# A change to a kernel

A Trainium2 kernel in raw Bass. Each change is traced through the code before it is run; then its result is given, and at the end why.

## The inputs

From the reference program:

~~~python
kernel_name = 'mk_gnn_resnorm_d2_gnn_r64_f189a7'
~~~

The reference program's inputs, by name, type and shape:

~~~text
x: float32 [50000, 256]
src: int32 [12500]
dst: int32 [12500]
edge_attr_256: float32 [12500, 256]
edge_attr_256_n2: float32 [12500, 256]
edge_type_2: int32 [12500]
L0_gnn_W_pre: float32 [256, 256]
L0_gnn_b_pre: float32 [256]
L0_gnn_W1: float32 [256, 256]
L0_gnn_b1: float32 [256]
L0_gnn_g1: float32 [256]
L0_gnn_be1: float32 [256]
L0_gnn_W2: float32 [256, 256]
L0_gnn_b2: float32 [256]
L0_gnn_g2: float32 [256]
L0_gnn_be2: float32 [256]
L1_gnn_W_rel: float32 [2, 256, 256]
L1_gnn_b_rel: float32 [2, 256]
L1_gnn_W_ih: float32 [1024, 256]
L1_gnn_b_ih: float32 [1024]
L1_gnn_b_hh: float32 [1024]
L1_gnn_W1: float32 [128, 256]
L1_gnn_b1: float32 [128]
L1_gnn_W2: float32 [128, 128]
L1_gnn_b2: float32 [128]
L1_gnn_W3: float32 [256, 128]
L1_gnn_b3: float32 [256]
~~~

## The kernel

This version passes the check below. Parts that the changes do not touch are left out, as marked.

~~~python
from dataclasses import dataclass
from contextlib import ExitStack, contextmanager
import numpy as np
import concourse.bass as bass
from concourse import mybir
F32 = mybir.dt.float32
F32R = mybir.dt.float32r
I32 = mybir.dt.int32
U8 = mybir.dt.uint8
ALU = mybir.AluOpType
ACT = mybir.ActivationFunctionType
P = 128
F = 256
FP = 260
C = F // P
J = 4
HELD, KEPT = 4, 17
# ... lines 18 to 22 left out
B = J * P
# ... lines 24 to 29 left out
class Shapes:
    def __init__(self, nodes, edges):
# ... lines 32 to 34 left out
        self.last_node = nodes - B
        self.dup = (self.NB * B - nodes) // J
        self.ET = -(-edges // P)
        self.EB = -(-self.ET // J)
# ... lines 39 to 85 left out
class FirstStage:
    turned: object
# ... lines 88 to 91 left out
def edges0(nc, A, K, S, c, used, block):
    def sb(name, shape, dt=F32):
        return c.enter_context(nc.sbuf_tensor(name, shape, dt))
    def sem(name):
        used.append(nc.alloc_semaphore(name))
        return used[-1]
    edge = K.ring[:, 0:3].rearrange("p n (j f) -> p n j f", j=J)
    attr, msg, e_l, bases, cont, e_h, small = K.shared_first
    raw_w0 = msg[:].rearrange("p a c e -> p (a c e)")[:, 0:3 * C * F].rearrange("p (n c o) -> p n c o", n=3, c=C)
    spare = K.sums[:, S.TC - 5 * J:S.TC].rearrange("p t f -> p (t f)")
    raw_rel = spare[:, 0:2 * C * F].rearrange("p (r c o) -> p r c o", r=2, c=C)
# ... lines 103 to 106 left out
    tiles = small[:, 9 * P:9 * P + 6 * S.TC].rearrange("p (n t) -> p n t", n=6)
    dst_i, nxt_i, slot = (tiles[:, n].bitcast(I32) for n in range(3))
# ... lines 109 to 117 left out
    slot_f, differs, pick = (tiles[:, n] for n in range(3, 6))
    gate = sb("gate", [P, GATES, C])
    cell, cell_t, hid = sb("cell", [P, C]), sb("cell_t", [P, C]), sb("hid", [P, C])
# ... lines 121 to 135 left out
    turned, added, hi_done, lo_done, u_done, gelu_done = (
# ... lines 137 to 140 left out
    EB = S.EB
    SIDE = 6
    @block.sync
    def _(sp):
# ... lines 145 to 173 left out
        sp.dma_start(b3[:], A["M_b3"].rearrange("(a f) -> a f", a=1).to_broadcast([P, F])).then_inc(wm_full, 16)
# ... lines 175 to 193 left out
    def _(pool):
        bound = pool.to_reg(S.N - 1)
        def gather(k):
            if k >= 3:
                pool.wait_ge(turned, k - 2)
            for j in range(J):
                t = k * J + j
                pool.indirect_dma_start(
                    out=edge[:, k % 3, j], out_offset=None, in_=A["x"],
                    in_offset=bass.IndirectOffsetOnAxis(ap=K.src[:, t:t + 1], axis=0),
                    bounds_check=bound, oob_is_err=False).then_inc(edge_full[k % 3], 16)
        pool.memset(K.ident[:], 0.0).then_inc(zeroed, 1)
        pool.wait_ge(zeroed, 1)
        pool.affine_select(out=K.ident[:], in_=K.ident[:], compare_op=ALU.not_equal, fill=1.0, base=0,
# ... lines 208 to 219 left out
    def _(pe):
        def turn(k):
            pe.wait_ge(edge_full[k % 3], 64 * (k // 3 + 1))
            if k >= 2:
                pe.wait_ge(added, k - 1)
            for cc in range(C):
                for j in range(J):
                    last = pe.transpose(pT[k % 2][:, cc, j * P:(j + 1) * P], edge[:, k % 3, j, cc * P:(cc + 1) * P],
                                        K.ident[:])
            last.then_inc(turned, 1)
        def dense(k):
# ... lines 231 to 233 left out
            for oc in range(C):
                for ic in range(C):
                    cols = slice(oc * P, (oc + 1) * P)
# ... lines 237 to 239 left out
        def back(k):
# ... lines 241 to 243 left out
            for j in range(J):
                for cc in range(C):
                    last = pe.transpose(pS[:, j, cc * P:(cc + 1) * P], msg[:, k % 3, cc, j * P:(j + 1) * P], K.ident[:])
            last.then_inc(backed, 1)
        def base_mlp(n):
# ... lines 249 to 254 left out
            elif n == 1:
                last = pe.matmul(pS[:, 0, 0:4], raw_m[:, M2 - M1], a1[:], start=True, stop=True)
            elif n == 2:
# ... lines 258 to 260 left out
            elif n == 3:
# ... lines 262 to 276 left out
        turn(0)
        turn(1)
        pe.wait_ge(w0_split, 2)
        for k in range(EB + 1):
            if k + 2 < EB:
                turn(k + 2)
# ... lines 283 to 291 left out
    def _(act):
# ... lines 293 to 295 left out
        def hi(k):
# ... lines 297 to 299 left out
            act.activation(e_h[:], attr[:, k % 4], ACT.Copy).then_inc(hi_done, 1)
# ... lines 301 to 309 left out
        def keep(k):
            act.wait_ge(backed, k + 1)
            act.activation(K.sums[:, k * J:(k + 1) * J], pS[:], ACT.Copy).then_inc(kept, 1)
# ... lines 313 to 336 left out
    def _(dve):
# ... lines 338 to 344 left out
        def add(k):
            dve.wait_ge(turned, k + 1)
            dve.wait_ge(attr_full[k % 4], 16 * (k // 4 + 1))
            dve.tensor_tensor(out=attr[:, k % 4], in0=pT[k % 2][:], in1=attr[:, k % 4], op=ALU.add).then_inc(added, 1)
        def lo(k):
            dve.wait_ge(hi_done, k + 1)
            dve.tensor_tensor(out=e_l[:], in0=attr[:, k % 4], in1=e_h[:].bitcast(F32),
                              op=ALU.subtract).then_inc(lo_done, 1)
        def message(k):
            dve.wait_ge(bases_full[k % 3], 16 * (k // 3 + 1))
            dve.wait_ge(gelu_done, k + 1)
            dve.tensor_tensor(out=msg[:, k % 3], in0=msg[:, k % 3], in1=bases[:, k % 3], op=ALU.mult).then_inc(msg_done, 1)
        def sums(k):
# ... lines 358 to 362 left out
            for cc in range(C):
                start = msg[:, (k - 1) % 3, cc, B - 1:B] if k else 0.0
                last = dve.tensor_tensor_scan(msg[:, k % 3, cc], cont[:, k * B:(k + 1) * B], msg[:, k % 3, cc], start,
                                              ALU.mult, ALU.add)
            last.then_inc(scanned, 1)
        def base_row():
            then(dve.memset(hid4[:], 0.0))
            dve.wait_ge(gates_on, 3)
            dve.tensor_tensor(out=cell[:], in0=gate[:, 0], in1=gate[:, 1], op=ALU.mult).then_inc(cell_done, 1)
            dve.wait_ge(gates_on, 4)
            then(dve.tensor_tensor(out=hid[:], in0=gate[:, 2], in1=cell_t[:], op=ALU.mult))
            dve.tensor_copy(hid4[:], hid[:].rearrange("p (c o) -> p c o", o=1).to_broadcast([P, C, 4])).then_inc(side_ready, 1)
# ... lines 375 to 380 left out
        def third_mlp():
# ... lines 382 to 384 left out
            for oc in range(C):
                last = dve.tensor_scalar(out=base4[:, oc], in0=pS[:, 1, oc * 4:(oc + 1) * 4], scalar1=K.b3_col[:, oc:oc + 1],
                                         scalar2=base_mv[:, 0:1], op0=ALU.add, op1=ALU.subtract)
            last.then_inc(side_ready, 1)
        def shifted_biases():
            moved = pS[:, 0, 0:2 * C * 4].rearrange("p (n o) -> p n o", o=4)[:, :, 0]
            then(dve.tensor_tensor(out=K.minus_rel_b[:], in0=moved, in1=K.rel_b, op=ALU.subtract))
            for r in range(2):
                for n in (r, r + 2):
                    last = dve.tensor_scalar(out=b4[:, :, n], in0=K.minus_rel_b[:, r * C:(r + 1) * C], scalar1=-1.0,
                                             scalar2=None, op0=ALU.mult)
            last.then_inc(side_ready, 1)
        def message_biases():
            through = pS[:, 0, 0:2 * C * 4].rearrange("p (r c o) -> p r c o", r=2, o=4)
            dve.tensor_tensor(out=K.shift[:], in0=b3[:], in1=K.base[:], op=ALU.subtract)
            dve.tensor_tensor(out=second_bias[:], in0=through[:, 1, :, 1], in1=K.rel_b[:, C:2 * C], op=ALU.add)
            then(dve.tensor_tensor(out=K.msg_b[:], in0=through[:, 0, :, 0], in1=K.rel_b[:, 0:C], op=ALU.add))
            dve.tensor_tensor(out=K.msg_db[:], in0=second_bias[:], in1=K.msg_b[:], op=ALU.subtract).then_inc(side_ready, 1)
# ... lines 403 to 407 left out
        dve.tensor_tensor(out=K.w0_l[:], in0=raw_w0, in1=K.w0_h[:].bitcast(F32), op=ALU.subtract).then_inc(w0_split, 1)
# ... lines 409 to 426 left out
        then(dve.tensor_tensor(out=pick[:], in0=K.dst_f[:], in1=slot_f[:], op=ALU.subtract))
        then(dve.tensor_tensor(out=pick[:], in0=pick[:], in1=differs[:], op=ALU.mult))
        dve.tensor_tensor(out=K.target[:], in0=pick[:], in1=slot_f[:], op=ALU.add)
        then(dve.tensor_scalar(out=late[:], in0=first_i[0:1, 1:S.early_tiles + 1], scalar1=float(S.first_pieces * S.piece),
                               scalar2=16.0 * (EB - S.first_pieces), op0=ALU.is_ge, op1=ALU.mult))
# ... lines 432 to 436 left out
        then(dve.tensor_scalar(out=begin[:], in0=begin_i[:], scalar1=float(S.last_node), scalar2=None, op0=ALU.min))
# ... lines 438 to 441 left out
        for k in range(EB):
# ... lines 443 to 446 left out
            message(k)
# ... lines 448 to 453 left out
    return FirstStage(turned, added, lo_done, kept, need_done)
def node_rows(t, S):
    full = t[0:(S.NB - 1) * B, :].rearrange("(n p j) f -> n p (j f)", p=P, j=J)
    def at(k):
        if isinstance(k, int) and k == S.NB - 1:
            return t[S.last_node:S.N, :].rearrange("(p j) f -> p (j f)", j=J)
# ... lines 460 to 465 left out
def bn_coefficients(sem, sb, K, which, stats, coef, name, rows_before):
# ... lines 467 to 469 left out
    step, var_ready, rstd_ready, ready = (sem(f"{name}_step"), sem(f"{name}_var_ready"), sem(f"{name}_rstd_ready"),
                                          sem(f"{name}_ready"))
    b, g, be = (K.bn[:, 3 * which + n] for n in range(3))
    def on_vector_part(dve, n):
        done = 2 * n
        first, end = (PARTS[n - 1] - 1 if n else 0), PARTS[n]
        for cc in range(C):
            last = dve.bn_aggr(part[:, n, cc], stats[:, cc, first:end].rearrange("p n s -> p (n s)"))
        last.then_inc(third, 1)
        dve.wait_ge(third, done + 1)
        half = rows_before(end) / 2.0
        for m in range(2):
            to = stats[:, :, end - 1, 3 * m:3 * m + 3]
            dve.memset(to[:, :, 0:1], half)
            dve.tensor_copy(to[:, :, 1:2], part[:, n, :, 0:1])
            last = dve.tensor_scalar(out=to[:, :, 2:3], in0=part[:, n, :, 1:2], scalar1=half, scalar2=None, op0=ALU.mult)
        last.then_inc(third, 1)
    def on_vector(dve):
        dve.wait_ge(third, 2 * len(PARTS))
        for cc in range(C):
# ... lines 490 to 495 left out
        dve.tensor_tensor(out=tmp[:, 1], in0=b, in1=tmp[:, 0], op=ALU.subtract)
        dve.wait_ge(rstd_ready, 1)
        dve.tensor_tensor(out=coef[:, 0], in0=g, in1=rstd[:], op=ALU.mult).then_inc(step, 1)
        dve.wait_ge(step, 3)
        dve.tensor_tensor(out=tmp[:, 0], in0=tmp[:, 1], in1=coef[:, 0], op=ALU.mult).then_inc(step, 1)
        dve.wait_ge(step, 4)
        dve.tensor_tensor(out=coef[:, 1], in0=tmp[:, 0], in1=be, op=ALU.add).then_inc(ready, 1)
# ... lines 503 to 505 left out
    return ready, on_vector_part, on_vector, on_pool
def scatter_tile(pool, A, K, t, done, bound):
    pool.indirect_dma_start(
        out=A["y"], out_offset=bass.IndirectOffsetOnAxis(ap=K.target[:, t:t + 1], axis=0),
        in_=K.sums[:, t], in_offset=None, compute_op=ALU.add,
        bounds_check=bound, oob_is_err=False).then_inc(done[t % 4], 16)
def scatter_one(pool, A, K, S, t, done, bound):
# ... lines 513 to 516 left out
    elif t == S.early_tiles:
        pool.wait_ge(K.copied, 16 * S.EB)
    scatter_tile(pool, A, K, t, done, bound)
# ... lines 520 to 529 left out
def dense12(nc, A, K, S, c, used, block, first):
    def sb(name, shape, dt=F32):
        return c.enter_context(nc.sbuf_tensor("d_" + name, shape, dt))
    def sem(name):
        used.append(nc.alloc_semaphore("d_" + name))
        return used[-1]
# ... lines 536 to 549 left out
    turned, relu_done, hi_done, lo_done, product, stats_done, h_done = (
        sem("turned"), sem("relu"), sem("hi"), sem("lo"), sem("product"), sem("stats"), sem("h_done"))
    hi2_scalar, hi2_vector, hi2_pool = sem("hi2_scalar"), sem("hi2_vector"), sem("hi2_pool")
    half_relu, half_hi, half_lo = sem("half_relu"), sem("half_hi"), sem("half_lo")
# ... lines 554 to 573 left out
    def wait_part(engine, g):
        if g >= NB + 3:
            engine.wait_ge(product, g - 2)
        elif g == NB + 2:
# ... lines 578 to 584 left out
    def kept_at(n):
        raw_wl, free = K.shared_sums[5].rearrange("p b o -> p (b o)"), K.shared_sums[6][:, FREE_USED:]
        for space, size in ((held, HELD), (K.shared_sums[0], 4), (raw_wl, KEPT_WEIGHTS), (free, KEPT_FREE)):
            if n < size:
                return space[:, n] if len(space.shape) == 3 else space[:, n * C * B:(n + 1) * C * B]
# ... lines 590 to 599 left out
    def _(sp):
        rows = node_rows(A["y"], S)
        def load(n):
            g = loads[n]
            layer, k = passes[g]
            if n < 4:
                sp.wait_ge(first.turned, S.EB)
            elif layer2(loads[n - 4]):
                sp.wait_ge(relu_done, loads[n - 4] - NB + 1)
            else:
                sp.wait_ge(turned, loads[n - 4] + 1)
# ... lines 611 to 633 left out
    def _(pool):
        bound = pool.to_reg(S.N - 1)
        def take_back(t):
            pool.wait_ge(halved, t // J + 1)
            passed = pool.value_load(K.passed[0:1, t:t + 1], min_val=1, max_val=NB)
            pool.wait_ge(turned, passed)
# ... lines 640 to 664 left out
    def _(pe):
        def turn(g):
            pe.wait_ge(full[g % 4], 16 * (g // 4 + 1))
            pe.wait_ge(*((lo_done, g - 1) if g >= 2 else (first.added, S.EB)))
            for cc in range(C):
                for j in range(J):
                    at = j * F + cc * P
                    last = pe.transpose(pT[g % 2][:, cc, j * P:(j + 1) * P], ring[:, g % 4, at:at + P], K.ident[:])
            last.then_inc(turned, 1)
        def multiply(g):
# ... lines 675 to 679 left out
            elif g < NB + 2:
                pe.wait_ge(h_done, g - 1)
            elif g >= NB + 4:
                pe.wait_ge(h_done, g - 3)
            high, low = parts_of(g)
            if g == NB:
                for ic in range(C):
                    pe.wait_ge(*((lo_done, g + 1) if ic == C - 1 else (half_lo, 1)))
                    for oc in range(C):
                        cols = slice(oc * P, (oc + 1) * P)
                        last = mm3(pe, bank(g)[:, oc], (K.w0_h[:, w, ic, cols], K.w0_l[:, w, ic, cols]),
                                   (high[:, ic], low[:, ic]), ic == 0, ic == C - 1)
                last.then_inc(product, 1)
                return
            for oc in range(C):
                for ic in range(C):
                    cols = slice(oc * P, (oc + 1) * P)
                    last = mm3(pe, bank(g)[:, oc], (K.w0_h[:, w, ic, cols], K.w0_l[:, w, ic, cols]),
                               (high[:, ic], low[:, ic]), ic == 0, ic == C - 1)
            last.then_inc(product, 1)
        turn(0)
        for g in range(2 * NB):
            if not layer2(g + 1):
                turn(g + 1)
            multiply(g)
    @block.scalar
    def _(act):
        for n in range(S.first_pieces + 5, S.EB):
            copy_piece(act, A, K, S, n)
        def hi(g):
            act.wait_ge(turned, g + 1)
            act.wait_ge(*((product, g - 1) if g >= 2 else (first.lo_done, S.EB)))
            act.activation(part_h[:, g % 2], pT[g % 2][:], ACT.Copy).then_inc(hi_done, 1)
        def relu(g):
# ... lines 714 to 717 left out
            for cc in range(C):
                last = act.activation(r[:, g % 2, cc], source(g)[:, cc * B:(cc + 1) * B], ACT.Relu,
                                      bias=coef[:, 1, cc:cc + 1], scale=coef[:, 0, cc:cc + 1])
# ... lines 721 to 723 left out
        def hi2(g):
            if hi_on_scalar(g):
                act.wait_ge(relu_done, g - NB + 1)
                wait_part(act, g)
                act.activation(parts_of(g)[0], r[:, g % 2], ACT.Copy).then_inc(hi2_scalar, 1)
        def out(g):
# ... lines 730 to 742 left out
            act.activation(target(g).rearrange("p (c n) -> p c n", c=C), bank(g)[:], ACT.Copy).then_inc(h_done, 1)
        def halve(n):
            act.wait_ge(K.landed, min((n + 1) * J, ET))
            piece = K.sums[:, n * J:(n + 1) * J]
            act.activation(piece, piece, ACT.Copy, scale=-0.5).then_inc(halved, 1)
# ... lines 748 to 768 left out
    def _(dve):
        def lo(g):
            dve.wait_ge(hi_done, g + 1)
            dve.tensor_tensor(out=part_l[:, g % 2], in0=pT[g % 2][:], in1=part_h[:, g % 2].bitcast(F32),
                              op=ALU.subtract).then_inc(lo_done, 1)
        def first_parts(g):
            high, low = parts_of(g)
            wait_part(dve, g)
            for cc in range(C):
                final = cc == C - 1
                dve.wait_ge(relu_done if final else half_relu, 1)
                dve.tensor_copy(high[:, cc], r[:, g % 2, cc]).then_inc(hi2_vector if final else half_hi, 1)
                dve.wait_ge(hi2_vector if final else half_hi, 1)
                dve.tensor_tensor(out=low[:, cc], in0=r[:, g % 2, cc], in1=high[:, cc].bitcast(F32),
                                  op=ALU.subtract).then_inc(lo_done if final else half_lo, 1)
        def parts(g):
# ... lines 785 to 788 left out
            elif hi_on_pool(g):
# ... lines 790 to 795 left out
            high, low = parts_of(g)
            dve.tensor_tensor(out=low, in0=r[:, g % 2], in1=high.bitcast(F32), op=ALU.subtract).then_inc(lo_done, 1)
# ... lines 798 to 828 left out
def dense3(nc, A, K, S, c, used, block, second):
    def sb(name, shape, dt=F32):
        return c.enter_context(nc.sbuf_tensor(name, shape, dt))
    def sem(name):
        used.append(nc.alloc_semaphore(name))
        return used[-1]
# ... lines 835 to 848 left out
    def real(k):
        return 0 <= k < NB
# ... lines 851 to 853 left out
    def _(sp):
# ... lines 855 to 862 left out
        def store(k):
            sp.wait_ge(o_done, k + 1)
            sp.wait_ge(root_kept, k + 1)
            some = slice(S.dup if order[k] == NB - 1 else 0, P)
# ... lines 867 to 883 left out
    def _(pe):
        pe.wait_ge(twice_done, 1)
        for k in range(NB):
# ... lines 887 to 891 left out
            for two in range(J // 2):
                pe.matmul(pN[k % 4][:, 2 * two:2 * two + 2].rearrange("p j f -> p (j f)"), twice[:],
                          y[:, k % 4, two * 2 * F:(two + 1) * 2 * F], start=True, stop=False)
            pe.wait_ge(relu_done, k + 1)
            for j in range(J):
                for cc in range(C):
                    last = pe.matmul(pN[k % 4][:, j, cc * P:(cc + 1) * P], r[:, k % 4, cc, j * P:(j + 1) * P], K.ident[:],
# ... lines 899 to 901 left out
    def _(act):
        def relu(k):
# ... lines 904 to 910 left out
            for cc in range(C):
                last = act.activation(r[:, k % 4, cc], block_k[:, cc * B:(cc + 1) * B], ACT.Relu,
                                      bias=K.coef2[:, 1, cc:cc + 1], scale=K.coef2[:, 0, cc:cc + 1])
            last.then_inc(relu_done, 1)
        def normed(k):
# ... lines 916 to 920 left out
            for j in range(J):
                last = act.activation(o[:, k % 4, j, 0:F], u[:, k % 3, j], ACT.Identity, bias=nb[:, n, j:j + 1],
                                      scale=rs[:, n, J + j:J + j + 1])
# ... lines 924 to 932 left out
    def _(pool):
        pool.tensor_scalar(out=twice[:], in0=K.ident[:], scalar1=2.0, scalar2=None, op0=ALU.mult).then_inc(twice_done, 1)
        second.coef_pool(pool)
        pool.memset(o[:, :, :, F:FP], 0.0).then_inc(pads_clear, 1)
        pool.wait_ge(pads_clear, 1)
        for n in range(-3, NB - 1):
            a, b, at = n + 3, n + 1, n % 4
            now = slice(0 if real(a) else J, 2 * J if real(b) else J)
# ... lines 941 to 948 left out
            pool.tensor_scalar(out=v[:, at, now], in0=st[:, at, now, 2], scalar1=1.0 / F, scalar2=EPS,
                               op0=ALU.mult, op1=ALU.add).then_inc(v_done, 1)
            if real(b):
                pool.tensor_scalar(out=nm[:, at], in0=st[:, at, J:2 * J, 1], scalar1=-1.0, scalar2=None, op0=ALU.mult)
# ... lines 953 to 955 left out
            if real(b):
                pool.tensor_tensor(out=nb[:, at], in0=nm[:, at], in1=rs[:, at, J:2 * J], op=ALU.mult).then_inc(nb_done, 1)
                if b >= 4:
                    pool.wait_ge(o_out[b % 4], 16 * (b // 4))
                pool.tensor_tensor(out=o[:, b % 4, :, F], in0=v[:, at, J:2 * J], in1=rs[:, at, J:2 * J],
                                   op=ALU.mult).then_inc(root_kept, 1)
    @block.vector
    def _(dve):
# ... lines 964 to 973 left out
        def second(k):
# ... lines 975 to 977 left out
            for j in range(J):
                last = dve.scalar_tensor_tensor(out=u[:, k % 3, j], in0=pN[k % 4][:, j], scalar=rs[:, (k - 3) % 4, j:j + 1],
                                                in1=K.base[:], op0=ALU.mult, op1=ALU.add)
# ... lines 981 to 992 left out
        dve.tensor_tensor(out=K.wl_l[:], in0=raw_wl[:], in1=K.wl_h[:].bitcast(F32), op=ALU.subtract)
def edges1(nc, A, K, S):
    with ExitStack() as c:
        used = c.enter_context(stage_semaphores(nc))
        def sb(name, shape, dt=F32):
            return c.enter_context(nc.sbuf_tensor(name, shape, dt))
        def sem(name):
            used.append(nc.alloc_semaphore("e1_" + name))
            return used[-1]
        def part(name, shape):
            return sb(name + "_h", shape, F32R), sb(name + "_l", shape, F32R)
        EB = S.EB
        HELD = 8
        xs, xd = sb("e1_xs", [P, 4, J, FP]), sb("e1_xd", [P, 2, J, FP])
        cont, has = sb("e1_cont", [P, 4, B], U8), sb("e1_has", [P, 4, 2, B], U8)
        bounce = sb("e1_bounce", [P, 2, J, FP])
        xt = part("e1_xt", [P, C, B])
        hid = [sb(f"e1_hid{r}", [P, C, B]) for r in range(2)]
        hidp = [part(f"e1_hidp{r}", [P, C, B]) for r in range(2)]
# ... lines 1012 to 1017 left out
        m1p, m2p = part("e1_m1p", [P, B]), part("e1_m2p", [P, B])
        u = sb("e1_u", [P, J, F])
        st = sb("e1_st", [P, J, 3])
        v, rs, nm, nb = sb("e1_v", [P, J]), sb("e1_rs", [P, J]), sb("e1_nm", [P, J]), sb("e1_nb", [P, J])
        o = sb("e1_o", [P, HELD, J, FP])
        pX = c.enter_context(nc.psum_tensor("pX", [P, C, B], F32))
        pR = c.enter_context(nc.psum_tensor("pR", [P, C, B], F32))
        pG = c.enter_context(nc.psum_tensor("pG", [P, C, B], F32))
        pM = c.enter_context(nc.psum_tensor("pM", [P, C * B], F32))
        pL = pM[:].rearrange("p (c e) -> p c e", c=C)
        pY = pM[:].rearrange("p (j f) -> p j f", j=J)
        xd_full = [sem(f"xd_full{b}") for b in range(2)]
        xs_first, xs_full = ([sem(f"{n}{b}") for b in range(4)] for n in ("xs_first", "xs_full"))
# ... lines 1031 to 1036 stand in the diff
        m_done, msg_done, summed, agg_hi, agg_lo = (sem(n) for n in ("m_done", "msg_done", "summed", "agg_hi", "agg_lo"))
        gate_done, gate_on, cell_done, cell_on, hn_done, hn_hi, hn_lo = (
            sem(n) for n in ("gate_done", "gate_on", "cell_done", "cell_on", "hn_done", "hn_hi", "hn_lo"))
        m1_done, m1_on, m1_hi, m1_lo, m2_done, m2_on, m2_hi, m2_lo = (
            sem(n) for n in ("m1_done", "m1_on", "m1_hi", "m1_lo", "m2_done", "m2_on", "m2_hi", "m2_lo"))
        biased = sem("biased")
        y_done, u_done, st_done, v_done, rs_done, nb_done, o_done = (
            sem(n) for n in ("y_done", "u_done", "st_done", "v_done", "rs_done", "nb_done", "o_done"))
        block = c.enter_context(nc.Block())
        def real(k):
            return 0 <= k < EB
        def tiles(k):
            return S.tail_tiles if k == EB - 1 else J
        def wide(k):
            return slice(0, tiles(k) * P)
        def rows_in(k):
            return 64 * (k // 2) + 16 * tiles(k)
        def rows_out(k):
            return 64 * (k // HELD) + 16 * tiles(k)
# ... lines 1056 to 1059 left out
        def _(sp):
            def load_has(k):
# ... lines 1062 to 1066 left out
                line = A["cont"][k * B:k * B + tiles(k) * P].rearrange("(a e) -> a e", a=1)
                sp.dma_start(cont[:, k % 4, wide(k)], line.to_broadcast([P, tiles(k) * P])).then_inc(cont_full[k % 4], 16)
            def source_rows(k):
                return A["x_src"][k * B:k * B + tiles(k) * P, :].rearrange("(j p) f -> p j f", p=P)
            def move_out(k):
                sp.wait_ge(picked[k % 2], 64 * (k // 2 - 2) + 16 * tiles(k))
                sp.dma_start(source_rows(k), bounce[:, k % 2, 0:tiles(k)]).then_inc(moved_out[k % 2], 16)
            def load_src(k):
                sp.wait_ge(moved_out[k % 2], 16 * (k // 2 - 1))
                sp.wait_ge(turned, k - 3)
                sp.dma_start(xs[:, k % 4, 0:tiles(k)], source_rows(k)).then_inc(xs_full[k % 4], 16)
# ... lines 1078 to 1080 left out
            for k in range(-2, EB):
                if k >= 1 and k + 3 < EB:
                    load_src(k + 3)
                if k >= 0 and k + 3 < EB:
                    load_has(k + 3)
                for n in picks(k):
                    move_out(n)
        @block.gpsimd
        def _(pool):
            last_node = pool.to_reg(S.N - 1)
            def fetch_src(k):
                for j in range(tiles(k)):
                    t = k * J + j
# ... lines 1094 to 1100 stand in the diff
                for j in range(tiles(k)):
                    t = k * J + j
                    pool.indirect_dma_start(
                        out=bounce[:, k % 2, j], out_offset=None, in_=A["out"],
                        in_offset=bass.IndirectOffsetOnAxis(ap=K.src[:, t:t + 1], axis=0),
                        bounds_check=last_node, oob_is_err=False).then_inc(picked[k % 2], 16)
            def fetch_dst(k):
                if k >= 2:
                    pool.wait_ge(u_done, k - 1)
                for j in range(tiles(k)):
                    t = k * J + j
                    pool.indirect_dma_start(
                        out=xd[:, k % 2, j], out_offset=None, in_=A["out"],
                        in_offset=bass.IndirectOffsetOnAxis(ap=K.dst_gather[:, t:t + 1], axis=0),
                        bounds_check=last_node, oob_is_err=False).then_inc(xd_full[k % 2], 16)
            def deviations(k):
                some = slice(0, tiles(k))
# ... lines 1118 to 1120 left out
                pool.tensor_scalar(out=nm[:, some], in0=st[:, some, 1], scalar1=-1.0, scalar2=None, op0=ALU.mult)
                pool.tensor_scalar(out=v[:, some], in0=st[:, some, 2], scalar1=1.0 / F, scalar2=EPS,
                                   op0=ALU.mult, op1=ALU.add).then_inc(v_done, 1)
# ... lines 1124 to 1126 left out
                pool.tensor_tensor(out=nb[:, some], in0=nm[:, some], in1=rs[:, some], op=ALU.mult).then_inc(nb_done, 1)
            def store(k):
                pool.wait_ge(o_done, k + 1)
                for j in range(tiles(k)):
                    t = k * J + j
                    pool.indirect_dma_start(
                        out=A["out"], out_offset=bass.IndirectOffsetOnAxis(ap=K.target[:, t:t + 1], axis=0),
                        in_=o[:, k % HELD, j], in_offset=None, bounds_check=last_node,
                        oob_is_err=False).then_inc(o_out[k % HELD], 16)
# ... lines 1136 to 1138 left out
            for k in range(-2, EB + 1):
                now = picks(k)
                if k < 0:
                    fetch_src(k + 4)
                if k == -1:
                    pool.memset(o[:, :, :, F:FP], 0.0).then_inc(pads_clear, 1)
                    pool.wait_ge(pads_clear, 1)
                for n in now[0:1]:
                    pick_src(n)
                if real(k - 1):
                    deviations(k - 1)
                if real(k + 1):
                    fetch_dst(k + 1)
# ... lines 1152 to 1158 stand in the diff
                        pool.wait_ge(picked[b], 64 * (final // 2 - 2) + 16 * tiles(final))
                if k >= HELD:
                    for _ in range(2):
                        if stored < min(k, EB):
                            store(stored)
                            stored += 1
            for b in range(HELD):
                last = EB - 1 - (EB - 1 - b) % HELD
# ... lines 1167 to 1176 stand in the diff
                last.then_inc(turned, 1)
            def relation(k, r):
                pe.wait_ge(xt_lo, k + 1)
                for oc in range(C):
                    if k or r:
                        pe.wait_ge(hid_done, C * (2 * k + r - 1) + oc + 1)
                    for ic in range(C):
                        blk = REL + (r * C + ic) * C + oc
                        last = mm3(pe, pR[:, oc, wide(k)], (K.wl_h[:, blk], K.wl_l[:, blk]), (xt[0][:, ic, wide(k)], xt[1][:, ic, wide(k)]),
                                   ic == 0, ic == C - 1)
                    last.then_inc(rel_done, 1)
            def second_layer(k):
                if k >= 2:
                    pe.wait_ge(u_done, k - 1)
                for oc in range(C):
                    for r in range(2):
                        if oc == 0:
                            pe.wait_ge(hid_lo, 2 * k + r + 1)
                        for ic in range(C):
                            blk = REL + (r * C + ic) * C + oc
                            last = mm3(pe, pL[:, oc, wide(k)], (K.wl_h[:, blk], K.wl_l[:, blk]),
                                       (hidp[r][0][:, ic, wide(k)], hidp[r][1][:, ic, wide(k)]), r == 0 and ic == 0,
                                       r == 1 and ic == C - 1)
                    last.then_inc(m_done, 1)
            def gates(k, g):
                for oc in range(C):
                    if g:
                        pe.wait_ge(gate_on, C * (GATES * k + g - 1) + oc + 1)
                    elif k:
                        pe.wait_ge((m1_hi, m2_hi)[oc], k)
                        pe.wait_ge((m1_on, m2_on)[oc], k)
                    for ic in range(C):
# ... lines 1209 to 1211 left out
                        last = mm3(pe, pG[:, oc, wide(k)], (K.wl_h[:, blk], K.wl_l[:, blk]),
                                   (aggp[0][:, ic, wide(k)], aggp[1][:, ic, wide(k)]), ic == 0, ic == C - 1)
                    last.then_inc(gate_done, 1)
            def mlp1(k):
                pe.wait_ge(hn_lo, k + 1)
                pe.wait_ge(gate_on, C * (GATES * k + GATES))
                for ic in range(C):
                    last = mm3(pe, pG[:, 0, wide(k)], (K.wl_h[:, M1 + ic], K.wl_l[:, M1 + ic]),
                               (hnp[0][:, ic, wide(k)], hnp[1][:, ic, wide(k)]), ic == 0, ic == C - 1)
                last.then_inc(m1_done, 1)
            def mlp2(k):
                pe.wait_ge(m1_lo, k + 1)
                mm3(pe, pG[:, 1, wide(k)], (K.wl_h[:, M2], K.wl_l[:, M2]), (m1p[0][:, wide(k)], m1p[1][:, wide(k)]), True,
                    True).then_inc(m2_done, 1)
            def mlp3(k):
                pe.wait_ge(m2_lo, k + 1)
                pe.wait_ge(biased, C * min(k + 2, EB))
                for j in range(tiles(k)):
# ... lines 1230 to 1237 stand in the diff
                if real(k + 1):
                    relation(k + 1, 1)
                if real(k):
                    gates(k, 0)
                if real(k - 1):
                    mlp3(k - 1)
                if real(k):
                    gates(k, 1)
                if real(k + 2):
                    turn(k + 2)
                if real(k):
                    gates(k, 2)
                if real(k + 1):
                    second_layer(k + 1)
# ... lines 1252 to 1254 left out
        def _(act):
            def turned_hi(k):
                act.wait_ge(turned, k + 1)
                if k >= 1:
                    act.wait_ge(rel_done, C * 2 * k)
                act.activation(xt[0][:, :, wide(k)], pX[:, :, wide(k)], ACT.Copy).then_inc(xt_hi, 1)
            def relation_hi(k, r):
                act.wait_ge(hid_done, C * (2 * k + r + 1))
                if k >= 1:
                    act.wait_ge(m_done, C * k)
                act.activation(hidp[r][0][:, :, wide(k)], hid[r][:, :, wide(k)], ACT.Copy).then_inc(hid_hi, 1)
            def message(k):
                for cc in range(C):
                    act.wait_ge(biased, C * k + cc + 1)
                    act.activation(msg[:, k % 2, cc, wide(k)], msg[:, k % 2, cc, wide(k)], ACT.Relu,
                                   bias=K.msg_b[:, cc:cc + 1]).then_inc(msg_done, 1)
            def sum_hi(k):
                if k >= 1:
                    act.wait_ge(gate_done, C * GATES * k)
                for cc in range(C):
                    act.wait_ge(summed, C * k + cc + 1)
                    act.activation(aggp[0][:, cc, wide(k)], msg[:, k % 2, cc, wide(k)], ACT.Copy).then_inc(agg_hi, 1)
            def gates(k, g, func):
# ... lines 1278 to 1281 left out
                for cc in range(C):
                    act.wait_ge(gate_done, C * (GATES * k + g) + cc + 1)
                    act.activation(gate[g][:, cc, wide(k)], pG[:, cc, wide(k)], func,
                                   bias=K.gate_b[:, g * C + cc:g * C + cc + 1]).then_inc(gate_on, 1)
            def first_mlp(k):
# ... lines 1287 to 1289 left out
                act.activation(m1p[0][:, wide(k)], pG[:, 0, wide(k)], ACT.Relu, bias=K.m_b[:, 0:1]).then_inc(m1_hi, 1)
                if k >= 1:
                    act.wait_ge(m1_lo, k)
                act.activation(m1[:, wide(k)], pG[:, 0, wide(k)], ACT.Relu, bias=K.m_b[:, 0:1]).then_inc(m1_on, 1)
            def second_mlp(k):
                act.wait_ge(m2_done, k + 1)
                if k >= 1:
                    act.wait_ge(y_done, k)
                act.activation(m2p[0][:, wide(k)], pG[:, 1, wide(k)], ACT.Relu, bias=K.m_b[:, 1:2]).then_inc(m2_hi, 1)
                if k >= 1:
                    act.wait_ge(m2_lo, k)
                act.activation(m2[:, wide(k)], pG[:, 1, wide(k)], ACT.Relu, bias=K.m_b[:, 1:2]).then_inc(m2_on, 1)
            def normed(k):
                act.wait_ge(nb_done, k + 1)
                if k >= HELD:
                    act.wait_ge(o_out[k % HELD], rows_out(k - HELD))
# ... lines 1306 to 1312 stand in the diff
                    second_mlp(k - 1)
                if real(k + 1):
                    relation_hi(k + 1, 0)
                    relation_hi(k + 1, 1)
                if real(k):
                    gates(k, 0, ACT.Sigmoid)
                    gates(k, 1, ACT.Tanh)
                if real(k + 2):
                    turned_hi(k + 2)
                if real(k):
                    act.wait_ge(cell_done, k + 1)
                    if k >= 1:
                        act.wait_ge(hn_done, k)
# ... lines 1326 to 1330 left out
                    act.activation(hnp[0][:, :, wide(k)], hn[:, :, wide(k)], ACT.Copy).then_inc(hn_hi, 1)
                if real(k - 1):
                    normed(k - 1)
                if real(k + 1):
                    message(k + 1)
# ... lines 1336 to 1338 left out
        def _(dve):
            def low(parts, whole, k, hi_done, lo_done, count):
                at = (..., wide(k))
                dve.wait_ge(hi_done, count)
                dve.tensor_tensor(out=parts[1][at], in0=whole[at], in1=parts[0][at].bitcast(F32),
                                  op=ALU.subtract).then_inc(lo_done, 1)
            def hidden(k, r, oc):
                dve.wait_ge(has_full[k % 4], 16 * (k // 4 + 1))
                dve.wait_ge(rel_done, C * (2 * k + r) + oc + 1)
                dve.scalar_tensor_tensor(out=hid[r][:, oc, wide(k)], in0=pR[:, oc, wide(k)], scalar=K.minus_rel_b[:, r * C + oc:r * C + oc + 1],
                                         in1=has[:, k % 4, r, wide(k)], op0=ALU.max, op1=ALU.mult).then_inc(hid_done, 1)
            def add_bias(k, cc):
                dve.wait_ge(m_done, C * k + cc + 1)
                if k >= 2:
                    dve.wait_ge(agg_lo, C * (k - 2) + cc + 1)
                    dve.wait_ge(summed, C * (k - 1) + cc + 1)
                dve.scalar_tensor_tensor(out=msg[:, k % 2, cc, wide(k)], in0=has[:, k % 4, 1, wide(k)], scalar=K.msg_db[:, cc:cc + 1],
                                         in1=pL[:, cc, wide(k)], op0=ALU.mult, op1=ALU.add).then_inc(biased, 1)
            def sums(k, cc):
                dve.wait_ge(cont_full[k % 4], 16 * (k // 4 + 1))
                dve.wait_ge(msg_done, C * k + cc + 1)
                if k:
                    dve.wait_ge(summed, C * (k - 1) + cc + 1)
                start = msg[:, (k - 1) % 2, cc, B - 1:B] if k else 0.0
                dve.tensor_tensor_scan(msg[:, k % 2, cc, wide(k)], cont[:, k % 4, wide(k)], msg[:, k % 2, cc, wide(k)], start,
                                       ALU.mult, ALU.add).then_inc(summed, 1)
            def sum_lo(k, cc):
# ... lines 1366 to 1372 stand in the diff
                if real(k - 1):
                    dve.wait_ge(m1_on, k)
                    low(m1p, m1, k - 1, m1_hi, m1_lo, k)
                if real(k + 1):
                    hidden(k + 1, 0, 0)
                if real(k):
                    sum_lo(k, 0)
                if real(k + 1):
                    hidden(k + 1, 0, 1)
                if real(k):
                    sum_lo(k, 1)
                if real(k - 1):
                    dve.wait_ge(m2_on, k)
                    low(m2p, m2, k - 1, m2_hi, m2_lo, k)
                if real(k + 1):
                    hidden(k + 1, 1, 0)
                    hidden(k + 1, 1, 1)
# ... lines 1390 to 1405 stand in the diff
                        row = xd[:, (k - 1) % 2, j]
                        last = dve.scalar_tensor_tensor(out=row[:, 0:F], in0=row[:, 0:F], scalar=row[:, F:F + 1], in1=K.shift[:],
                                                        op0=ALU.mult, op1=ALU.add)
                    last.then_inc(xd_ready, 1)
                    dve.wait_ge(y_done, k)
                    dve.wait_ge(xd_ready, k)
                    if k >= 2:
                        dve.wait_ge(o_done, k - 1)
                    if k >= 2:
                        dve.wait_ge(nb_done, k - 1)
                    some = slice(0, tiles(k - 1))
                    dve.tensor_tensor(out=u[:, some], in0=xd[:, (k - 1) % 2, some, 0:F], in1=pY[:, some],
                                      op=ALU.add).then_inc(u_done, 1)
                    dve.wait_ge(u_done, k)
                    for p in range(tiles(k - 1) // 2):
                        two = slice(2 * p, 2 * p + 2)
                        last = dve.bn_stats(st[:, two].rearrange("p j s -> p (j s)"), u[:, two].rearrange("p j f -> p f j"))
                    last.then_inc(st_done, 1)
                if real(k):
# ... lines 1425 to 1427 left out
                    dve.tensor_tensor(out=cell[:, :, wide(k)], in0=gate[0][:, :, wide(k)], in1=gate[1][:, :, wide(k)],
                                      op=ALU.mult).then_inc(cell_done, 1)
                if real(k + 2):
                    low(xt, pX, k + 2, xt_hi, xt_lo, k + 3)
                if real(k):
                    dve.wait_ge(gate_on, C * (GATES * k + GATES))
                    dve.wait_ge(cell_on, k + 1)
                    dve.tensor_tensor(out=hn[:, :, wide(k)], in0=gate[2][:, :, wide(k)], in1=cell_t[:, :, wide(k)],
                                      op=ALU.mult).then_inc(hn_done, 1)
                    low(hnp, hn, k, hn_hi, hn_lo, k + 1)
                if real(k + 1):
                    add_bias(k + 1, 0)
                    add_bias(k + 1, 1)
class Persistent:
    def __init__(self, nc, c, S):
        def sb(name, shape, dt=F32):
            return c.enter_context(nc.sbuf_tensor("k_" + name, shape, dt))
        self.ident = sb("ident", [P, P])
        self.w0_h, self.w0_l = sb("w0_h", [P, 3, C, F], F32R), sb("w0_l", [P, 3, C, F], F32R)
        self.shift = sb("shift", [P, F])
# ... lines 1448 to 1461 left out
        self.base = sb("base", [P, F])
        self.copied = c.enter_context(nc.semaphore("copied"))
        self.added = [c.enter_context(nc.semaphore(f"added{n}")) for n in range(4)]
# ... lines 1465 to 1467 left out
def build(nc, A, nodes, edges):
    S = Shapes(nodes, edges)
    for name, shape in (("y", (S.N, F)), ("x_src", (S.TC * P, FP)),
# ... lines 1471 to 1476 left out
    with ExitStack() as c:
        def sb(name, shape, dt=F32):
            return nc.sbuf_tensor("k_" + name, shape, dt)
        K = Persistent(nc, c, S)
# ... lines 1481 to 1486 left out
        K.wl_h, K.wl_l = (c.enter_context(nc.sbuf_tensor(name, [P, NBLK, P], F32R, side="right")) for name in ("k_wl_h", "k_wl_l"))
        with ExitStack() as inner:
# ... lines 1489 to 1491 left out
            def same_place(space, *groups):
                made = []
                for group in groups:
                    with ExitStack() as place:
                        made.append([place.enter_context(space(name, shape, dt)) for name, shape, dt in group])
                        if group is groups[-1]:
                            inner.enter_context(place.pop_all())
                return made
            (K.sums,), (_, *K.shared_parts), K.shared_sums = same_place(
                nc.sbuf_tensor, (("sums", [P, S.TC, F], F32),),
                (("d_ahead", [P, HELD_SUMS * J * F], F32), ("d_third_h", [P, C, B], F32R), ("d_third_l", [P, C, B], F32R)),
                (("d3_h2", [P, 4, C * B], F32), ("d3_y", [P, 4, J * F], F32), ("d3_r", [P, 4, C, B], F32),
                 ("d3_u", [P, 3, J, F], F32), ("d3_o", [P, 4, J, FP], F32), ("d3_raw_wl", [P, NBLK, P], F32),
                 ("d3_free", [P, S.TC * F - 4 * (3 * C * B + J * F // 4 * 3 + J * FP) - NBLK * P], F32)))
            K.ring = room("ring", [P, 4, J * F])
# ... lines 1507 to 1514 left out
            K.pT, K.pN = same_place(
                nc.psum_tensor,
                (("pT0", [P, C, B], F32), ("pT1", [P, C, B], F32), ("pU", [P, C, B], F32), ("pS", [P, J, F], F32)),
                [(f"d3_pN{n}", [P, J, F], F32) for n in range(4)])
# ... lines 1519 to 1526 left out
def laid_out(i):
    E = i["src"].shape[0]
    S = Shapes(i["x"].shape[0], E)
# ... lines 1530 to 1533 left out
    def turned(v):
# ... lines 1535 to 1537 left out
    before = np.concatenate([np.full(1, -5, np.int32), dst[:-1]]).reshape(S.TC, P)
    after = np.concatenate([dst[1:], np.full(1, -1, np.int32)]).reshape(S.TC, P)
    W_rel, W_ih = i["L1_gnn_W_rel"], i["L1_gnn_W_ih"]
    W1, W2, W3 = i["L1_gnn_W1"], i["L1_gnn_W2"], i["L1_gnn_W3"]
    chunks = [slice(n * P, (n + 1) * P) for n in range(4 * C)]
# ... lines 1543 to 1551 left out
    return {
# ... lines 1553 to 1557 left out
        "attr_t": turned(i["edge_attr_256"]), "bases_t": turned(i["edge_attr_256_n2"]),
        "w0": np.stack([i["L0_gnn_" + n].reshape(C, P, F).transpose(1, 0, 2) for n in ("W_pre", "W1", "W2")], 1),
# ... lines 1560 to 1562 left out
def kernel(**inputs):
# ... lines 1564 to 1574 left out
    return run_bass_kernel_spmd(nc, [arrays], core_ids=[0]).results[0]["out_0"][:, 0:F]
~~~

## The check

Each version is built for the chip and then run in the instruction-level simulator with its race detector on. The run must end, and the outputs must be finite and agree with the reference within bounds. A version can fail by a data race, a semaphore race, a deadlock, NaN or inf, wrong values, a read of memory that it has not written, or a refusal by the build. The simulator fills memory that was never written with NaN and refuses most reads of bytes that still belong to an earlier tile.

## Change 1, to the kernel above

~~~diff
--- before.py
+++ after.py
@@ -1031,6 +1031,8 @@
         o_out = [sem(f"o_out{b}") for b in range(HELD)]
         picked, moved_out = ([sem(f"{n}{b}") for b in range(2)] for n in ("picked", "moved_out"))
         scaled, pads_clear, xd_ready = sem("scaled"), sem("pads_clear"), sem("xd_ready")
+        tile_in = [sem(f"tile_in{j}") for j in range(J)]
+        half_turned, half_hi = sem("half_turned"), sem("half_hi")
         has_full, cont_full = ([sem(f"{n}{b}") for b in range(4)] for n in ("has_full", "cont_full"))
         turned, xt_hi, xt_lo = (sem(n) for n in ("turned", "xt_hi", "xt_lo"))
         rel_done, hid_done, hid_hi, hid_lo = (sem(n) for n in ("rel_done", "hid_done", "hid_hi", "hid_lo"))
@@ -1094,7 +1096,7 @@
                     pool.indirect_dma_start(
                         out=xs[:, k, j], out_offset=None, in_=A["out"],
                         in_offset=bass.IndirectOffsetOnAxis(ap=K.src[:, t:t + 1], axis=0),
-                        bounds_check=last_node, oob_is_err=False).then_inc(xs_first[k], 16)
+                        bounds_check=last_node, oob_is_err=False).then_inc(xs_first[k] if k else tile_in[j], 16)
             def pick_src(k):
                 if k >= 6:
                     pool.wait_ge(moved_out[k % 2], 16 * (k // 2 - 2))
@@ -1152,7 +1154,9 @@
                 for n in now[1:]:
                     pick_src(n)
                 if k == HELD - 1:
-                    for b in range(4):
+                    for j in range(J):
+                        pool.wait_ge(tile_in[j], 16)
+                    for b in range(1, 4):
                         pool.wait_ge(xs_first[b], 64)
                     for b in range(2):
                         final = EB - 1 - (EB - 1 - b) % 2
@@ -1167,10 +1171,17 @@
                 pool.wait_ge(o_out[b], rows_out(last))
         @block.tensor
         def _(pe):
+            def turn_first():
+                for j in range(J):
+                    pe.wait_ge(scaled, j + 1)
+                    for cc in range(C):
+                        last = pe.transpose(pX[:, cc, j * P:(j + 1) * P], xs[:, 0, j, cc * P:(cc + 1) * P], K.ident[:])
+                    if j == J // 2 - 1:
+                        last.then_inc(half_turned, 1)
+                last.then_inc(turned, 1)
             def turn(k):
-                pe.wait_ge(scaled, k + 1)
-                if k >= 1:
-                    pe.wait_ge(xt_lo, k)
+                pe.wait_ge(scaled, k + J)
+                pe.wait_ge(xt_lo, k)
                 for cc in range(C):
                     for j in range(tiles(k)):
                         last = pe.transpose(pX[:, cc, j * P:(j + 1) * P], xs[:, k % 4, j, cc * P:(cc + 1) * P], K.ident[:])
@@ -1230,8 +1241,14 @@
                     cols = slice(j * P, (j + 1) * P)
                     last = mm3(pe, pY[:, j], (m2p[0][:, cols], m2p[1][:, cols]), (w3(K.wl_h), w3(K.wl_l)), True, True)
                 last.then_inc(y_done, 1)
-            for k in range(-2, EB + 1):
-                if real(k + 1):
+            turn_first()
+            relation(0, 0)
+            turn(1)
+            relation(0, 1)
+            relation(1, 0)
+            second_layer(0)
+            for k in range(EB + 1):
+                if real(k + 1) and k:
                     relation(k + 1, 0)
                 if real(k - 1):
                     mlp2(k - 1)
@@ -1306,7 +1323,14 @@
                 for j in range(tiles(k)):
                     last = act.activation(o[:, k % HELD, j, 0:F], u[:, j], ACT.Identity, bias=nb[:, j:j + 1], scale=rs[:, j:j + 1])
                 last.then_inc(o_done, 1)
-            for k in range(-2, EB + 1):
+            for half, ready in ((slice(0, B // 2), half_turned), (slice(B // 2, B), turned)):
+                act.wait_ge(ready, 1)
+                act.activation(xt[0][:, :, half], pX[:, :, half], ACT.Copy).then_inc(half_hi if ready is half_turned else xt_hi, 1)
+            relation_hi(0, 0)
+            turned_hi(1)
+            relation_hi(0, 1)
+            message(0)
+            for k in range(EB + 1):
                 if real(k):
                     sum_hi(k)
                 if real(k - 1):
@@ -1366,7 +1390,33 @@
                 dve.wait_ge(agg_hi, C * k + cc + 1)
                 dve.tensor_tensor(out=aggp[1][:, cc, wide(k)], in0=msg[:, k % 2, cc, wide(k)],
                                   in1=aggp[0][:, cc, wide(k)].bitcast(F32), op=ALU.subtract).then_inc(agg_lo, 1)
-            for k in range(-2, EB + 1):
+            def scale(k):
+                for j in range(tiles(k)):
+                    if k == 0:
+                        dve.wait_ge(tile_in[j], 16)
+                    elif j == 0:
+                        dve.wait_ge(*((xs_first[k], 64) if k < 4 else (xs_full[k % 4], 16 * (k // 4))))
+                    row = xs[:, k % 4, j]
+                    last = dve.tensor_scalar(out=row[:, 0:F], in0=row[:, 0:F], scalar1=row[:, F:F + 1], scalar2=None,
+                                             op0=ALU.mult)
+                    if k == 0 and j < J - 1:
+                        last.then_inc(scaled, 1)
+                last.then_inc(scaled, 1)
+            scale(0)
+            for half, hi_half in ((slice(0, B // 2), half_hi), (slice(B // 2, B), xt_hi)):
+                dve.wait_ge(hi_half, 1)
+                last = dve.tensor_tensor(out=xt[1][:, :, half], in0=pX[:, :, half], in1=xt[0][:, :, half].bitcast(F32), op=ALU.subtract)
+            last.then_inc(xt_lo, 1)
+            scale(1)
+            for r in range(2):
+                hidden(0, r, 0)
+                hidden(0, r, 1)
+            low(hidp[0], hid[0], 0, hid_hi, hid_lo, 1)
+            low(xt, pX, 1, xt_hi, xt_lo, 2)
+            low(hidp[1], hid[1], 0, hid_hi, hid_lo, 2)
+            add_bias(0, 0)
+            add_bias(0, 1)
+            for k in range(EB + 1):
                 if real(k):
                     sums(k, 0)
                     sums(k, 1)
@@ -1390,16 +1440,7 @@
                     low(hidp[0], hid[0], k + 1, hid_hi, hid_lo, 2 * k + 3)
                     low(hidp[1], hid[1], k + 1, hid_hi, hid_lo, 2 * k + 4)
                 if real(k + 2):
-                    b = (k + 2) % 4
-                    if k < 2:
-                        dve.wait_ge(xs_first[b], 64)
-                    else:
-                        dve.wait_ge(xs_full[b], 16 * ((k + 2) // 4))
-                    for j in range(tiles(k + 2)):
-                        row = xs[:, b, j]
-                        last = dve.tensor_scalar(out=row[:, 0:F], in0=row[:, 0:F], scalar1=row[:, F:F + 1], scalar2=None,
-                                                 op0=ALU.mult)
-                    last.then_inc(scaled, 1)
+                    scale(k + 2)
                 if real(k - 1):
                     dve.wait_ge(xd_full[(k - 1) % 2], rows_in(k - 1))
                     for j in range(tiles(k - 1)):
~~~

### Trace

1. The diff, in order.
   - New semaphores: `tile_in[0..3]`, `half_turned`, `half_hi`.
   - `fetch_src(0)` increments `tile_in[j]` in place of `xs_first[0]`.
   - The Pool drain waits on each `tile_in[j]`, then on `xs_first[1..3]`.
   - `turn_first` on the tensor engine writes `pX` tile by tile and increments `half_turned` midway. `turn(k)` now waits `scaled >= k + J`.
   - A written-out tensor-engine prologue replaces trips -2 and -1. `relation(1, 0)` moves before the loop.
   - A scalar-engine prologue makes two half copies from `pX` to `xt[0]`, then runs the rest of the first two trips.
   - The vector engine gets `scale(k)`, a prologue with two half subtractions from `pX` to `xt[1]`, and the remaining early work.
   - The old scaling block is replaced by `scale(k + 2)`.

2. Counts of `scaled`. In `scale(0)` tiles 0, 1 and 2 increment inside the loop, and tile 3 through the final `last.then_inc(scaled, 1)`, so the total is 4 = J. `scale(1)` makes 5 and `scale(2)` makes 6. `turn(1)` waits for 5, `turn(2)` for 6, and `turn(EB-1)` for EB+3, which equals 4+(EB-1). `turn_first` waits 1, 2, 3, 4. The numbers agree.

3. Gather semaphores. Each of the four gathers of block 0 adds 16 to its own `tile_in[j]`, and `scale(0)` waits 16 before reading tile j. Full increments guard each tile, and no two DMAs share one of these semaphores. Blocks 1 to 3 still give 64 on `xs_first[k]`, and `scale(1)` waits 64 at j == 0. For k = 4, `xs_full[0]` is awaited at 16, the same value that the removed block used. The drain covers all the renamed semaphores. `xs_first[0]` stays at zero and nobody waits on it.

4. Can the new prologue lock up?
   - Tensor: `turn_first`, `relation(0,0)` (xt_lo 1), `turn(1)` (scaled 5, xt_lo 1), `relation(0,1)` (hid_done 1, 2), `relation(1,0)` (xt_lo 2, hid_done 3, 4), `second_layer(0)` (hid_lo 1, 2).
   - Vector: four `hidden` calls need rel_done 1 to 4, which come from the two relations of block 0. They yield hid_done 4. Then `low(hidp[0])` needs hid_hi 1.
   - Scalar: `relation_hi(0,0)` needs hid_done 2 and gives hid_hi 1. `turned_hi(1)` needs turned 2 and rel_done 4, both available before `relation(1,0)`, and gives xt_hi 2.
   - Vector then raises xt_lo to 2, which frees `relation(1,0)`. `relation_hi(0,1)` gives hid_hi 2, and hid_lo reaches 2, which frees `second_layer(0)`. m_done 1 and 2 feed `add_bias(0,*)`, and `biased` feeds `message(0)`.
   No cycle appears.

5. Join with the loop. At k = 0 the tensor engine skips `relation(1,0)`, already done. `relation(1,1)` waits hid_done 5, made by `hidden(1,0,0)` in the vector engine's k = 0 trip. That call needs rel_done 5, already given by the early relation. At a middle trip such as k = 3, `relation(4,0)`, `turn(5)` and `scale(5)` are issued in the loop as before. At k = EB the `real` guards skip missing blocks. The trip counts match.

6. Half operands. B is 512, so `half` is 0:256 or 256:512. The scalar engine writes `xt[0][:, :, 0:256]` and then the upper part; the vector engine does the same in `xt[1]` after `half_hi` or `xt_hi`. Together the halves cover both chunks before `xt_lo` becomes 1. `xt_lo` rides on the second vector subtraction; the queue is in order, and `relation(0,0)` then has both parts. The vector engine reads only one PSUM tensor. The F32R output and bitcast match the forms used in `low`. These operands are legal.

7. PSUM banks of `pX`. Its shape is `[P, C, B]` in F32, with C = 2 and B = 512. One chunk is 512 x 4 = 2048 bytes, exactly one bank. Chunk cc = 0 takes one bank and cc = 1 the next. The split into halves is along columns, so each half touches both banks on all 128 partitions.

8. What does the tensor engine do once `half_turned` is 1? That increment rides on the j = 1, cc = 1 transpose. The loop goes on to `pe.wait_ge(scaled, 3)` and then writes `pX[:, 0, 256:384]` and `pX[:, 1, 256:384]`, then 384:512 after scaled 4. The only waits in front are on `scaled`, raised by the vector engine's `scale(0)`, which itself waits only for `tile_in[j]`. Nothing waits for the scalar engine.

9. Meanwhile `act.wait_ge(half_turned, 1)` releases the copy reading `pX[:, :, 0:256]`, in both banks. The tensor engine's writes for j = 2 and 3 go to the same banks in the same quadrants. The bytes are disjoint, yet the Trainium skill's PSUM page says that a TensorE write and another engine's access to one bank and quadrant at once collide even at disjoint columns, and that guarding has to go by bank and quadrant. Does some other line order them? `half_hi` is awaited only by the vector engine, and `turn_first` has no wait on it. The pair is unordered.

10. A second pair. After `half_hi` the vector engine reads `pX[:, :, 0:256]`, while the scalar engine, after `turned`, reads `pX[:, :, 256:512]`. `scale(0)` is already over, so by that point only `half_hi` is awaited. Both engines read the same two banks with no order between them; the same page counts reads against reads as a collision. The vector read can also be concurrent with late tensor-engine writes of tiles 2 and 3.

11. Does the kernel elsewhere split one bank between engines in this way? `relation` waits `hid_done` per `oc`, each a separate bank of `pR`; `gates` waits `gate_on` per `oc`; `add_bias` waits `m_done` per bank. In those places the hand-over unit is a whole bank. The new split is at half a bank, which the column form `pX[:, :, half]` does not separate.

12. Weighing. The counts, the order of the prologue and the SBUF hand-overs close. The unordered bank sharing between the tensor engine's second-half transposes and the scalar engine's first-half copy is missing an order on every schedule, and the reads of the two engines add a second such pair. It comes at the very start of the last stage. The forecast is a race report over PSUM banks of `pX`; the remaining doubt is whether the detector judges by bank or by the bytes, which are disjoint.

Verdict before the run: it fails with a data race (chance of passing: 12 in 100).

### Result

The version failed with a data race.

~~~text
PsumBankConflict: PSUM bank conflict (core 0): Activation READ(pX) and the earlier PE WRITE(pX) both use PSUM bank 0, partitions 0-31, and nothing orders them: the earlier instruction is PE instruction #4843 and engine Activation is only synchronized with PE instructions through #4842.
Prior Instruction I-18766 :  PE Matmult wait:S[e1_scaled]>=3 out=[dt.float32@pX_set+256:[[1024, 128], [1, 128]]] in=[dt.float32@k_ident_set:[[128, 128], [1, 128]], dt.float32@e1_xs_set+520:[[4160, 128], [1, 128]]] start_tensor_calc=True stop_tensor_calc=True is_transpose=True tile_size=(128, 128) tile_position=(0, 0) 
Current Instruction I-22221 : ACT Activation wait:S[e1_half_turned]>=1 out=[dt.float32r@e1_xt_h_set:[[1024, 128], [512, 2], [1, 256]]] in=[dt.float32@pX_set:[[1024, 128], [512, 2], [1, 256]], 0, 1, 0] func=ActivationFunctionType.Copy  update:S[e1_half_hi]++1
~~~

## Trying a fix

Step 9 found it: `turn_first` writes tile 2 at `pX_set+256`, PE instruction #4843 behind `e1_scaled` 3, while the Activation read behind `e1_half_turned` 1 covers PSUM bank 0 and knows PE only through #4842. Step 10's Activation and vector reads need separation too. Giving each half its own bank cures both pairs and keeps the overlap; added waits would remove it.

~~~diff
--- before.py
+++ after.py
@@ -1176,5 +1176,6 @@
                     pe.wait_ge(scaled, j + 1)
                     for cc in range(C):
-                        last = pe.transpose(pX[:, cc, j * P:(j + 1) * P], xs[:, 0, j, cc * P:(cc + 1) * P], K.ident[:])
+                        at = (cc * (J // 2) + j % (J // 2)) * P
+                        last = pe.transpose(pX[:, j // (J // 2), at:at + P], xs[:, 0, j, cc * P:(cc + 1) * P], K.ident[:])
                     if j == J // 2 - 1:
                         last.then_inc(half_turned, 1)
@@ -1326,5 +1327,6 @@
             for half, ready in ((slice(0, B // 2), half_turned), (slice(B // 2, B), turned)):
                 act.wait_ge(ready, 1)
-                act.activation(xt[0][:, :, half], pX[:, :, half], ACT.Copy).then_inc(half_hi if ready is half_turned else xt_hi, 1)
+                half_bank = pX[:, half.start // (B // 2)].rearrange("p (c n) -> p c n", c=C)
+                act.activation(xt[0][:, :, half], half_bank, ACT.Copy).then_inc(half_hi if ready is half_turned else xt_hi, 1)
             relation_hi(0, 0)
             turned_hi(1)
@@ -1406,5 +1408,6 @@
             for half, hi_half in ((slice(0, B // 2), half_hi), (slice(B // 2, B), xt_hi)):
                 dve.wait_ge(hi_half, 1)
-                last = dve.tensor_tensor(out=xt[1][:, :, half], in0=pX[:, :, half], in1=xt[0][:, :, half].bitcast(F32), op=ALU.subtract)
+                half_bank = pX[:, half.start // (B // 2)].rearrange("p (c n) -> p c n", c=C)
+                last = dve.tensor_tensor(out=xt[1][:, :, half], in0=half_bank, in1=xt[0][:, :, half].bitcast(F32), op=ALU.subtract)
             last.then_inc(xt_lo, 1)
             scale(1)
~~~

Tiles 0 and 1 fill bank 0 of `pX`, tiles 2 and 3 bank 1, each with chunk 0 in its first 256 columns and chunk 1 after it. The first copy and subtraction touch bank 0 only, the second ones bank 1. `turn(1)` waits for `xt_lo` 1, after all four reads, so the usual layout can return. `xt` keeps its layout and no count changes. The remaining risk is a later fault in the new prologue that this one hid, perhaps against a left-out line. Chance of passing: 87 in 100.

The patched version passed the check.

The pass confirms that with each half of block 0 in its own bank of `pX` the checker finds no unordered pair, and that the early prologue hid no second fault it can see. The patched version was not run on a chip. The patch cures the fault: no wait is added, and both overlaps stay. It gives up only the usual column layout of `pX` for block 0. The three hunks were tested together, so the scalar and vector separation is not proven alone.

## Why change 1 failed

The deciding rule, in the message and the Trainium skill's PSUM page, is that accesses by different engines to one bank and quadrant must be ordered, even for disjoint columns. Before the change, `turned` covered the whole block before a reader started, the vector engine's read waited for `xt_hi`, and `turn(k)` waited for `xt_lo` from k = 1 on.

A chip would be exposed too: the skill page reports a collision error, with wrong reads, when such accesses overlap. How often they would overlap here was not measured.

The trace in hindsight. The forecast was right. Step 9 decided it, with the bank arithmetic of step 7 and the missing wait of step 8. The recounts agree: `scaled` ends `scale(0)` at 4, `relation(1, 0)` waits for `hid_done` 3 and 4, and `turned_hi(1)` waits for `rel_done` 4. The doubt in step 12 is settled: the detector judges by bank and partitions, not bytes. The second pair of step 10, scalar and vector reads of one `pX` bank, is not named by the message; the patched version lacks it, because the vector engine reads bank 0 of `pX` while the scalar engine reads bank 1. No deciding step rested on left-out lines.

To carry over. When a change hands a PSUM tensor over in parts to start a reader sooner, check that each part is whole banks or separate quadrants, or that waits order the engines: disjoint columns of one bank and quadrant still need that order.
